# A change to a kernel

A Trainium2 kernel in raw Bass. Each change is traced through the code before it is run; then its result is given, and at the end why.

## The inputs

From the reference program:

~~~python
kernel_name = 'mk_hybrid_d1_jaxref_r4_cbfbf7'
_drawn_inputs = setup_inputs
def setup_inputs(seed: int=0):
    np.random.seed(seed)
    _w = jnp.asarray
    def _L0_attn_a_setup():
        import jax, jax.numpy as jnp
        import numpy as np
        D_MODEL = 256
        N_HEAD = 16
        SEQ = 512
        BATCH = 2
        key = jax.random.key(seed)
        x = jax.random.normal(key, (BATCH, SEQ, D_MODEL), dtype=jnp.float32)
        return {'x': x}
    _L0_attn_a_in = _L0_attn_a_setup()
    def _L0_attn_b_setup():
        import jax, jax.numpy as jnp
        import numpy as np
        B, S, D = (4, 512, 256)
        GAMMA = 1.0
        key = jax.random.key(seed)
        ks = jax.random.split(key, 9)
        scale = 1.0 / np.sqrt(D)
        return {'x': jax.random.normal(ks[0], (B, S, D), dtype=jnp.float32), 'Wq': jax.random.normal(ks[1], (D, D), dtype=jnp.float32) * scale, 'bq': jax.random.normal(ks[2], (D,), dtype=jnp.float32) * 0.01, 'Wk': jax.random.normal(ks[3], (D, D), dtype=jnp.float32) * scale, 'bk': jax.random.normal(ks[4], (D,), dtype=jnp.float32) * 0.01, 'Wv': jax.random.normal(ks[5], (D, D), dtype=jnp.float32) * scale, 'bv': jax.random.normal(ks[6], (D,), dtype=jnp.float32) * 0.01, 'Wo': jax.random.normal(ks[7], (D, D), dtype=jnp.float32) * scale, 'bo': jax.random.normal(ks[8], (D,), dtype=jnp.float32) * 0.01}
    _L0_attn_b_in = _L0_attn_b_setup()
    def _L0_ffn_setup():
        import jax, jax.numpy as jnp
        import numpy as np
        B, T, D, F_FF, E, K = (8, 512, 256, 1024, 8, 2)
        key = jax.random.key(seed)
        ks = jax.random.split(key, 6)
        s = 1.0 / np.sqrt(D)
        return {'x': jax.random.normal(ks[0], (B, T, D), jnp.float32), 'Wr': jax.random.normal(ks[1], (D, E), jnp.float32) * s, 'W1': jax.random.normal(ks[2], (E, D, F_FF), jnp.float32) * s, 'b1': jax.random.normal(ks[3], (E, F_FF), jnp.float32) * 0.01, 'W2': jax.random.normal(ks[4], (E, F_FF, D), jnp.float32) * (1.0 / np.sqrt(F_FF)), 'b2': jax.random.normal(ks[5], (E, D), jnp.float32) * 0.01}
    _L0_ffn_in = _L0_ffn_setup()
    _d = {'L0_attn_a_x': _L0_attn_a_in['x'], 'L0_attn_b_Wq': _L0_attn_b_in['Wq'], 'L0_attn_b_bq': _L0_attn_b_in['bq'], 'L0_attn_b_Wk': _L0_attn_b_in['Wk'], 'L0_attn_b_bk': _L0_attn_b_in['bk'], 'L0_attn_b_Wv': _L0_attn_b_in['Wv'], 'L0_attn_b_bv': _L0_attn_b_in['bv'], 'L0_attn_b_Wo': _L0_attn_b_in['Wo'], 'L0_attn_b_bo': _L0_attn_b_in['bo'], 'L0_ffn_Wr': _L0_ffn_in['Wr'], 'L0_ffn_W1': _L0_ffn_in['W1'], 'L0_ffn_b1': _L0_ffn_in['b1'], 'L0_ffn_W2': _L0_ffn_in['W2'], 'L0_ffn_b2': _L0_ffn_in['b2']}
    _x0 = _d['L0_attn_a_x']
    _d['L0_attn_a_x'] = jax.random.normal(jax.random.fold_in(jax.random.key(seed), 1), (2, 2048, 256), dtype=_x0.dtype)
    del _x0
    return _d
def setup_inputs(seed=0):
    import zlib
    import numpy as np
    out = dict(_drawn_inputs(seed))
    spreads = {}
    factors = {'L0_attn_b_bv': 7.633, 'L0_attn_b_bo': 8.0, 'L0_ffn_b1': 8.0, 'L0_ffn_b2': 6.736}
    for name, (base, spread) in spreads.items():
        noise = np.random.default_rng([zlib.crc32(name.encode()), seed]).standard_normal(out[name].shape)
        drawn = base * np.exp(spread * noise) if base else spread * noise
        out[name] = jnp.asarray(drawn.astype(out[name].dtype))
    for name, factor in factors.items():
        out[name] = (out[name] * factor).astype(out[name].dtype)
    return out
~~~

## The kernel

This version passes the check below. Parts that the changes do not touch are left out, as marked.

~~~python
from contextlib import ExitStack
import numpy as np
import concourse.bass as bass
from concourse import mybir
F32 = mybir.dt.float32
F32R = mybir.dt.float32r
F16 = mybir.dt.float16
U32 = mybir.dt.uint32
I32 = mybir.dt.int32
ALU = mybir.AluOpType
ACT = mybir.ActivationFunctionType
AX = mybir.AxisListType
P = 128
EPS = 1e-5
NB, S, D = 2, 2048, 256
TILES = S // P
CHUNK = 512
CHUNKS = S // CHUNK
# ... lines 19 to 23 left out
E, F = 8, 1024
FT = F // P
TOPK = 2
class Program:
    def __init__(self, nc, ctx, args):
# ... lines 29 to 38 left out
        self.stats = sb("stats", [P, TILES, 6], F32)
# ... lines 40 to 45 left out
    def sb(self, ctx):
        return lambda name, shape, dt: ctx.enter_context(self.nc.sbuf_tensor(name, shape, dt))
    def ps(self, ctx):
        return lambda name, shape, dt: ctx.enter_context(self.nc.psum_tensor(name, shape, dt))
# ... lines 50 to 57 left out
class Norm:
    CHAIN = 11
    def __init__(self, pr, st, b):
        self.pr, self.b = pr, b
        self.s_stats, self.s_aggr, self.s_chain = pr.sems(st, f"stats{b}", f"aggr{b}", f"newton{b}")
    def stats(self, dve, t):
        dve.bn_stats(self.pr.stats[:, t, :], self.pr.x[:, self.b * TILES + t, :]).then_inc(self.s_stats, 1)
    def rest(self, dve):
        pr, b = self.pr, self.b
        for t in range(TILES):
            dve.wait_ge(self.s_stats, t + 1)
            dve.bn_aggr(pr.mv[:, b, t, :], pr.stats[:, t, :]).then_inc(self.s_aggr, 1)
        dve.wait_ge(self.s_aggr, TILES)
        v, y, a, c = pr.vare[:], pr.rstd[:, b, :], pr.newton[:, 0, :], pr.newton[:, 1, :]
        dve.tensor_scalar(v, pr.mv[:, b, :, 1], EPS, None, ALU.add).then_inc(self.s_chain, 1)
        dve.wait_ge(self.s_chain, 1)
        dve.tensor_scalar(y.bitcast(I32), v.bitcast(I32), -0.5, float(0x5F3759DF), ALU.mult, ALU.add)\
           .then_inc(self.s_chain, 1)
        for i in range(3):
            dve.wait_ge(self.s_chain, 3 * i + 2)
            dve.scalar_tensor_tensor(out=a, in0=v, scalar=-0.5, in1=y, op0=ALU.mult, op1=ALU.mult).then_inc(self.s_chain, 1)
            dve.wait_ge(self.s_chain, 3 * i + 3)
            dve.tensor_tensor(c, a, y, ALU.mult).then_inc(self.s_chain, 1)
            dve.wait_ge(self.s_chain, 3 * i + 4)
            dve.scalar_tensor_tensor(out=y, in0=c, scalar=1.5, in1=y, op0=ALU.add, op1=ALU.mult).then_inc(self.s_chain, 1)
        dve.wait_ge(self.s_chain, self.CHAIN)
    def whole(self, dve):
        for t in range(TILES):
            self.stats(dve, t)
        self.rest(dve)
def setup(pr):
    nc = pr.nc
    s_x, s_w, s_zero, s_made, s_turned = pr.sems("setup", "x", "w", "zero", "made", "turned")
# ... lines 91 to 125 left out
def head_attention(pr, b):
    nc, x = pr.nc, pr.x
    st = f"a{b}"
    with ExitStack() as ctx:
# ... lines 130 to 143 left out
        turned = scores[:].bitcast(F16)
        heads_out = ps(f"{st}_out", [P, 2, CHUNK], F32)
        norm = Norm(pr, st, b) if b == 0 else None
# ... lines 147 to 151 left out
        steps, group_end = [], []
        for c in range(CHUNKS):
            for g in range(GROUPS):
                for kt in range(TPC * (c + 1)):
                    steps.append((c, g, kt))
                group_end.append(len(steps))
        masked = []
        for n, (c, g, kt) in enumerate(steps):
            if kt >= TPC * c:
                masked += [2 * n, 2 * n + 1]
        masks_by = [sum(1 for u in masked if u <= i) for i in range(2 * len(steps))]
# ... lines 163 to 165 left out
        with nc.Block() as block:
            @block.vector
            def _(dve):
                dve.memset(fixed[:].bitcast(F32), 0.0).then_inc(s_zero, 1)
                if norm is not None:
                    norm.whole(dve)
                for t in range(TILES + 2):
# ... lines 173 to 181 left out
                    if t >= 2:
# ... lines 183 to 187 left out
                        src = turned[:, 3 + u % 3, :].rearrange("p (r n) -> p r n", r=PAIRS)
                        dve.tensor_copy(view[0:64, :, 0, :], src[0:64]).then_inc(s_efix, 1)
                        dve.tensor_copy(view[64:128, :, 1, :], src[64:128]).then_inc(s_efix, 1)
                for i, (c, g) in enumerate((c, g) for c in range(CHUNKS) for g in range(GROUPS)):
# ... lines 192 to 204 left out
                    if i == 4:
                        next_norm.whole(dve)
            @block.scalar
            def _(act):
                for t in range(TILES + 2):
# ... lines 210 to 217 left out
                    if t >= 2:
                        u = t - 2
                        act.wait_ge(s_tmov, u + 1)
                        act.activation(moving[:, :, u * P:(u + 1) * P],
                                       turned[:, u % 3, :].rearrange("p (r n) -> p r n", r=PAIRS), ACT.Copy).then_inc(s_emov, 1)
                for n, (c, g, kt) in enumerate(steps):
# ... lines 224 to 245 left out
            def _(pe):
                for t in range(TILES):
# ... lines 248 to 253 left out
                    for split, bank, turned_tile in ((split_m, t % 3, s_tmov), (split_f, 3 + t % 3, s_tfix)):
                        for r in range(PAIRS):
                            mm = pe.transpose(turned[:, bank, r * P:(r + 1) * P],
# ... lines 257 to 264 left out
                def products(n):
                    c, g, kt = steps[n]
# ... lines 267 to 282 left out
                for n, (c, g, kt) in enumerate(steps):
# ... lines 284 to 288 left out
                            pe.wait_ge(s_exp, u - SR + 1)
                        for h in range(2):
                            head = 4 * g + 2 * a + h
                            mm = pe.matmul(scores[:, 2 * (u % SR) + h, 0:w], fixed[:, head, kt * P:(kt + 1) * P],
                                           moving[:, head // 2, q0:q0 + w], start=True, stop=True)
                        mm.then_inc(s_scores, 1)
                    if n >= 1:
                        products(n - 1)
                    if turned_groups < len(group_end) and n == group_end[turned_groups] + 2:
                        turn_out(turned_groups)
                        turned_groups += 1
                products(len(steps) - 1)
                for i in range(turned_groups, len(group_end)):
                    turn_out(i)
class NormedColumns:
    RING = 4
    def __init__(self, pr, st, sb, banks):
        self.pr, self.banks = pr, banks
        self.xn = sb(f"{st}_xn", [P, self.RING, D], F32)
        self.hi = sb(f"{st}_xhi", [P, KD, S], F32R)
        self.lo = sb(f"{st}_xlo", [P, KD, S], F32R)
        self.s_xn, self.s_turn, self.s_hi, self.s_lo = pr.sems(st, "xn", "turn", "xhi", "xlo")
    def bank(self, use):
        return self.banks[use % len(self.banks)].rearrange("p (k n) -> p k n", k=KD)
    def norm(self, dve, use, b, pair):
        if use >= self.RING // 2:
            dve.wait_ge(self.s_turn, use - self.RING // 2 + 1)
        for i in range(2):
            t = 2 * pair + i
            dve.tensor_scalar(self.xn[:, (2 * use + i) % self.RING, :], self.pr.x[:, b * TILES + t, :],
                              self.pr.mv[:, b, t, 0:1], self.pr.rstd[:, b, t:t + 1], ALU.subtract, ALU.mult)\
               .then_inc(self.s_xn, 1)
    def turn(self, pe, use):
        n = len(self.banks)
        if use >= n:
            pe.wait_ge(self.s_lo, use - n + 1)
        pe.wait_ge(self.s_xn, 2 * use + 2)
        for i in range(2):
            for k in range(KD):
                mm = pe.transpose(self.bank(use)[:, k, i * P:(i + 1) * P],
                                  self.xn[:, (2 * use + i) % self.RING, k * P:(k + 1) * P], self.pr.ident[:])
        mm.then_inc(self.s_turn, 1)
    def high(self, act, use, pair):
        act.wait_ge(self.s_turn, use + 1)
        act.activation(self.hi[:, :, 2 * P * pair:2 * P * (pair + 1)], self.bank(use), ACT.Copy).then_inc(self.s_hi, 1)
    def low(self, dve, use, pair):
        dve.wait_ge(self.s_hi, use + 1)
        cols = slice(2 * P * pair, 2 * P * (pair + 1))
        dve.tensor_tensor(self.lo[:, :, cols], self.bank(use), self.hi[:, :, cols].bitcast(F32), ALU.subtract)\
           .then_inc(self.s_lo, 1)
def split_product(pe, out, fixed_hi, fixed_lo, moving_hi, moving_lo, first, last):
    pe.matmul(out, fixed_hi, moving_hi, start=first, stop=False)
    pe.matmul(out, fixed_hi, moving_lo, start=False, stop=False)
    return pe.matmul(out, fixed_lo, moving_hi, start=False, stop=last)
def add_columns(pr, st, turn_bank, b=0):
    s_turned, s_added = pr.sems(st, "result_turned", "result_added")
    def tensor(pe, c, half, result, s_result):
        n = c * (TPC // 2) + half
        pe.wait_ge(s_result, KD * (c + 1))
        if n >= 1:
            pe.wait_ge(s_added, n)
        for t in range(2):
            for k in range(KD):
                q = (2 * half + t) * P
                mm = pe.transpose(turn_bank[:, (t * KD + k) * P:(t * KD + k + 1) * P], result[:, k, q:q + P], pr.ident[:])
        mm.then_inc(s_turned, 1)
    def vector(dve, c, half):
        n = c * (TPC // 2) + half
        dve.wait_ge(s_turned, n + 1)
        xv = pr.x[:, b * TILES + c * TPC + 2 * half:b * TILES + c * TPC + 2 * half + 2, :]
        dve.tensor_tensor(xv, xv, turn_bank[:].rearrange("p (t d) -> p t d", t=2), ALU.add).then_inc(s_added, 1)
    return tensor, vector, s_turned, s_added
def mixture(pr, layer):
    nc = pr.nc
    st = f"f{layer}"
    with ExitStack() as ctx:
        sb, ps = pr.sb(ctx), pr.ps(ctx)
        raw1 = sb(f"{st}_raw1", [P, TOPK, KD, F], F32)
        raw2 = sb(f"{st}_raw2", [P, TOPK, FT, D], F32)
        w1h = sb(f"{st}_w1h", [P, TOPK, KD, F], F32R)
# ... lines 369 to 375 stand in the diff
        ysb = sb(f"{st}_y", [P, KD, CHUNK], F32)
        xp = sb(f"{st}_xp", [P, 4, D], F32)
        BR = TOPK * (FT + KD)
        brow = sb(f"{st}_brow", [BR, P], F32)
        bcol = sb(f"{st}_bcol", [P, NB, BR], F32)
        b2w = sb(f"{st}_b2w", [P, NB, 2, KD], F32)
        pooled = sb(f"{st}_pooled", [P, KD], F32)
        logits = sb(f"{st}_logits", [1, E], F32)
        best = sb(f"{st}_best", [1, 8], F32)
        best_i = sb(f"{st}_best_i", [1, NB, 8], U32)
        gate = sb(f"{st}_gate", [1, 8], F32)
        gates = sb(f"{st}_gates", [P, NB, TOPK], F32)
        hps = ps(f"{st}_h", [P, 2, CHUNK], F32)
        yps = ps(f"{st}_ypsum", [P, 2 * KD, CHUNK], F32)
        misc = ps(f"{st}_misc", [P, CHUNK], F32)
        side = ps(f"{st}_side", [P, CHUNK], F32)
        cols = NormedColumns(pr, st, sb, [side[:]])
        norms = {b: Norm(pr, st, b) for b in range(NB)}
        (s_xp, s_sum, s_pooled, s_logit, s_logits, s_best, s_besti, s_diff, s_tanh, s_gate, s_spread, s_gates,
         s_b2w, s_bturn, s_bcol) = pr.sems(
            st, "xp", "sum", "pooled", "logit", "logits", "best", "besti", "diff", "tanh", "gate", "spread", "gates",
            "b2w", "bturn", "bcol")
        s_braw, s_wh, s_wl, s_h, s_gelu, s_hh, s_hl, s_used, s_y = pr.sems(
            st, "braw", "wh", "wl", "h", "gelu", "hh", "hl", "used", "y")
        s_raw = pr.sems(st, "raw1_0", "raw2_0", "raw1_1", "raw2_1")
        add_tensor, add_vector, s_rturned, s_added = add_columns(pr, st, misc)
        CS = TOPK * FT
        BS = CHUNKS * CS
        steps = [(q, c, e, j) for q in range(NB) for c in range(CHUNKS) for e in range(TOPK) for j in range(FT)]
        WP = 16
        def part(i):
            e, w, k = i // 8, (i % 8) // 4, i % 4
            if w == 0:
                views = [m[:, e, :, 256 * k:256 * k + 256] for m in (raw1, w1h, w1l)]
# ... lines 410 to 415 stand in the diff
            c, a = divmod(at, CS)
            last_batch = q == NB - 1
            if not (last_batch and c == CHUNKS - 1):
                first = {7: 0, 10: 1}
                pair = lambda i: (q, 2 * (c + 1) + i) if c < CHUNKS - 1 else (q + 1, i)
                for f, i in first.items():
# ... lines 422 to 450 stand in the diff
            def _(sp):
                for q in range(NB):
                    sp.wait_ge(s_besti, q + 1)
                    for e in range(TOPK):
                        n = sp.value_load(best_i[0:1, q, e:e + 1], min_val=0, max_val=E - 1)
                        if q >= 1:
                            sp.wait_ge(s_wl, WP * (q - 1) + 8 * e + 4)
                        sp.dma_start(raw1[:, e], pr.W1[bass.ds(n, 1)].rearrange("o (k p) f -> p (o k) f", p=P)).then_inc(s_raw[2 * e], 16)
                        if q >= 1:
                            sp.wait_ge(s_bturn, q)
                        sp.dma_start(brow[FT * e:FT * e + FT, :], pr.b1[bass.ds(n, 1)].rearrange("o (j p) -> (o j) p", p=P)).then_inc(s_braw, 16)
                        o = TOPK * FT + KD * e
                        sp.dma_start(brow[o:o + KD, :], pr.b2[bass.ds(n, 1)].rearrange("o (k p) -> (o k) p", p=P)).then_inc(s_braw, 16)
                        if q >= 1:
                            sp.wait_ge(s_wl, WP * (q - 1) + 8 * e + 8)
                        sp.dma_start(raw2[:, e], pr.W2[bass.ds(n, 1)].rearrange("o (j p) d -> p (o j) d", p=P)).then_inc(s_raw[2 * e + 1], 16)
# ... lines 467 to 476 stand in the diff
                        q, t = what
                        pe.wait_ge(s_xp, TILES * q + t + 1)
                        if t == 0 and q >= 1:
                            pe.wait_ge(cols.s_lo, use[0])
                        for k in range(KD):
# ... lines 482 to 501 stand in the diff
                        pe.wait_ge(s_wl, WP * q + 8 * e + j // 2 + 1)
                    if e == 0 and j == 0:
                        pe.wait_ge(cols.s_lo, (TILES // 2) * q + 2 * (c + 1))
                    if n >= 2:
                        pe.wait_ge(s_gelu, n - 1)
                    for k in range(KD):
                        mm = split_product(pe, hps[:, n % 2, :], w1h[:, e, k, j * P:(j + 1) * P], w1l[:, e, k, j * P:(j + 1) * P],
                                           cols.hi[:, k, c * CHUNK:(c + 1) * CHUNK], cols.lo[:, k, c * CHUNK:(c + 1) * CHUNK],
                                           k == 0, k == KD - 1)
                    mm.then_inc(s_h, 1)
                def down(n):
                    q, c, e, j = steps[n]
                    chunk = CHUNKS * q + c
                    if c == 0:
                        pe.wait_ge(s_wl, WP * q + 8 * e + 4 + j // 2 + 1)
                    if e == 0 and j == 0 and chunk >= 2:
                        pe.wait_ge(s_y, KD * (chunk - 1))
                    pe.wait_ge(s_hl, n + 1)
                    for k in range(KD):
                        mm = split_product(pe, yps[:, KD * (chunk % 2) + k, :], w2h[:, e, j, k * P:(k + 1) * P],
                                           w2l[:, e, j, k * P:(k + 1) * P], hh[:, n % HR, :], hl[:, n % HR, :],
                                           e == 0 and j == 0, e == TOPK - 1 and j == FT - 1)
# ... lines 524 to 534 stand in the diff
                    if n < len(steps):
                        for work in beside(n):
                            do(*work)
                for half in range(2):
                    add_tensor(pe, NB * CHUNKS - 1, half, ysb, s_y)
            @block.scalar
            def _(act):
                use = [0]
                def do(kind, what):
                    if kind == "turn":
                        cols.high(act, use[0], what[1])
                        use[0] += 1
                    elif kind == "route":
                        act.wait_ge(s_diff, what + 1)
                        act.activation(gate[0:1, 2:3], gate[0:1, 0:1], ACT.Tanh, scale=0.5).then_inc(s_tanh, 1)
                        act.activation(gate[0:1, 3:4], gate[0:1, 0:1], ACT.Tanh, scale=-0.5).then_inc(s_tanh, 1)
                    elif kind == "weights":
                        q, i = what
                        arrived, (raw, hi, lo) = part(i)
                        act.wait_ge(arrived, 16 * (q + 1))
                        if q >= 1:
                            last = (q - 1) * BS + (CHUNKS - 1) * CS + FT * (i // 8 + 1)
                            act.wait_ge(s_h if i % 8 < 4 else s_used, last)
                        act.activation(hi, raw, ACT.Copy).then_inc(s_wh, 1)
                for work in before:
                    do(*work)
                for n, (q, c, e, j) in enumerate(steps):
                    if c == 0 and e == 0 and j == 0:
                        act.wait_ge(s_bcol, q + 1)
                    act.wait_ge(s_h, n + 1)
                    if n >= HR:
                        act.wait_ge(s_hl, n - HR + 1)
                    act.activation(gel[:, n % HR, :], hps[:, n % 2, :], ACT.Gelu, bias=bcol[:, q, FT * e + j:FT * e + j + 1])\
                       .then_inc(s_gelu, 1)
                    for work in beside(n):
                        do(*work)
            @block.vector
            def _(dve):
                normed, lows = [0], [0]
                def do(kind, what):
                    if kind == "norm":
                        q, pair = what
                        cols.norm(dve, normed[0], q, pair)
# ... lines 578 to 600 stand in the diff
                        dve.max(best[:], logits[:]).then_inc(s_best, 1)
# ... lines 602 to 611 stand in the diff
                        q = what
                        dve.wait_ge(s_bturn, q + 1)
                        dve.tensor_copy(bcol[:, q, :], side[:, 0:BR]).then_inc(s_bcol, 1)
                        dve.wait_ge(s_bcol, q + 1)
                        dve.wait_ge(s_gates, q + 1)
                        o = TOPK * FT
                        dve.tensor_scalar(b2w[:, q, 0, :], bcol[:, q, o:o + KD], gates[:, q, 0:1], None, ALU.mult).then_inc(s_b2w, 1)
                        dve.wait_ge(s_b2w, 2 * q + 1)
                        dve.scalar_tensor_tensor(out=b2w[:, q, 1, :], in0=bcol[:, q, o + KD:o + 2 * KD], scalar=gates[:, q, 1:2],
                                                 in1=b2w[:, q, 0, :], op0=ALU.mult, op1=ALU.add).then_inc(s_b2w, 1)
                    elif kind == "weights":
                        q, i = what
                        arrived, (raw, hi, lo) = part(i)
                        dve.wait_ge(s_wh, WP * q + i + 1)
                        dve.tensor_tensor(lo, raw, hi.bitcast(F32), ALU.subtract).then_inc(s_wl, 1)
                def result(chunk):
                    q = chunk // CHUNKS
                    dve.wait_ge(s_used, (chunk + 1) * CS)
                    dve.wait_ge(s_b2w, 2 * (q + 1))
                    if chunk >= 1:
                        dve.wait_ge(s_rturned, (TPC // 2) * chunk)
                    for k in range(KD):
                        dve.tensor_scalar(ysb[:, k, :], yps[:, KD * (chunk % 2) + k, :], b2w[:, q, 1, k:k + 1], None, ALU.add)\
                           .then_inc(s_y, 1)
                for work in before:
                    do(*work)
                for n, (q, c, e, j) in enumerate(steps):
                    dve.wait_ge(s_gelu, n + 1)
                    if n >= HR:
                        dve.wait_ge(s_used, n - HR + 1)
                    dve.tensor_scalar(hh[:, n % HR, :], gel[:, n % HR, :], gates[:, q, e:e + 1], None, ALU.mult).then_inc(s_hh, 1)
                    dve.wait_ge(s_hh, n + 1)
# ... lines 644 to 653 stand in the diff
                for half in range(2):
                    add_vector(dve, NB * CHUNKS - 1, half)
class DistanceWeights:
    def __init__(self, pr, ctx):
        nc = pr.nc
        sb = pr.sb(ctx)
        self.hi, self.lo = {}, {}
        for name in ("q", "k", "vo"):
            self.hi[name] = sb(f"w{name}_hi", [P, KD, D], F32R)
            self.lo[name] = sb(f"w{name}_lo", [P, KD, D], F32R)
        s_w, s_vturn, s_vcol, s_vo, s_bvo, s_vo32, s_hi, s_lo, s_bias = pr.sems(
            "dw", "w", "vturn", "vcol", "vo", "bvo", "vo32", "hi", "lo", "bias")
        with ExitStack() as tmp:
            tsb, ps = pr.sb(tmp), pr.ps(tmp)
            raw = {n: tsb(f"w{n}_raw", [P, KD, D], F32) for n in ("q", "k", "v", "o", "vo")}
            vcol = tsb("wv_turned", [P, KD, D], F32)
            turn = ps("dw_turn", [P, KD, D], F32)
            prod = ps("dw_prod", [P, KD, D], F32)
            bias = ps("dw_bias", [P, KD], F32)
            block = tmp.enter_context(nc.Block())
            @block.sync
            def _(sp):
                for n, w in (("v", pr.Wv), ("o", pr.Wo), ("q", pr.Wq), ("k", pr.Wk)):
                    sp.dma_start(raw[n][:], w.rearrange("(k p) n -> p k n", p=P)).then_inc(s_w, 16)
            @block.tensor
            def _(pe):
                pe.wait_ge(s_w, 64)
                for r in range(KD):
                    for k in range(KD):
                        mm = pe.transpose(turn[:, k, r * P:(r + 1) * P], raw["v"][:, r, k * P:(k + 1) * P], pr.ident[:])
                mm.then_inc(s_vturn, 1)
                pe.wait_ge(s_vcol, 1)
                for r in range(KD):
                    for k in range(KD):
                        mm = pe.matmul(prod[:, r, :], vcol[:, k, r * P:(r + 1) * P], raw["o"][:, k, :],
                                       start=(k == 0), stop=(k == KD - 1))
                mm.then_inc(s_vo, 1)
                for m in range(KD):
                    for k in range(KD):
                        mm = pe.matmul(bias[:, m:m + 1], raw["o"][:, k, m * P:(m + 1) * P], pr.bias_b[:, 2, k:k + 1],
                                       start=(k == 0), stop=(k == KD - 1))
                mm.then_inc(s_bvo, 1)
            @block.vector
            def _(dve):
                dve.wait_ge(s_vturn, 1)
                dve.tensor_copy(vcol[:], turn[:]).then_inc(s_vcol, 1)
                dve.wait_ge(s_vo, 1)
                dve.tensor_copy(raw["vo"][:], prod[:]).then_inc(s_vo32, 1)
                dve.wait_ge(s_vo32, 1)
                dve.wait_ge(s_w, 64)
                for n in ("q", "k", "vo"):
                    dve.tensor_copy(self.hi[n][:], raw[n][:]).then_inc(s_hi, 1)
                for i, n in enumerate(("q", "k", "vo")):
                    dve.wait_ge(s_hi, i + 1)
                    dve.tensor_tensor(self.lo[n][:], raw[n][:], self.hi[n][:].bitcast(F32), ALU.subtract).then_inc(s_lo, 1)
                dve.wait_ge(s_bvo, 1)
                dve.tensor_tensor(pr.bvo[:], bias[:], pr.bias_b[:, 3, :], ALU.add).then_inc(s_bias, 1)
def distance_weights(pr, ctx):
    return DistanceWeights(pr, ctx)
def distance_attention(pr, b, w):
    nc = pr.nc
    st = f"b{b}"
    with ExitStack() as ctx:
        sb, ps = pr.sb(ctx), pr.ps(ctx)
        hi = {n: sb(f"{st}_{n}hi", [P, KD, S], F32R) for n in "qk"}
        lo = {n: sb(f"{st}_{n}lo", [P, KD, S], F32R) for n in "qk"}
        vhi = sb(f"{st}_vhi", [P, TILES, D], F32R)
        vlo = sb(f"{st}_vlo", [P, TILES, D], F32R)
        qsq = sb(f"{st}_qsq", [P, S], F32)
        nksq = sb(f"{st}_nksq", [P, TILES], F32)
        banks = ps(f"{st}_banks", [P, 3, CHUNK], F32)
        outs = ps(f"{st}_outs", [P, 2 * KD, CHUNK], F32)
        misc = ps(f"{st}_misc", [P, CHUNK], F32)
        with ExitStack() as part:
            psb = pr.sb(part)
            cols = NormedColumns(pr, st, psb, [banks[:, i, :] for i in range(3)])
            qk32 = psb(f"{st}_qk32", [P, 2, KD, CHUNK], F32)
            square = psb(f"{st}_square", [P, 2, KD, CHUNK], F32)
            s_v, s_vhi, s_vlo, s_p, s_p32, s_phi, s_plo, s_sq, s_len, s_lenc = pr.sems(
                st, "v", "vhi", "vlo", "p", "p32", "phi", "plo", "sq", "len", "lenc")
            tasks = [(n, c) for n in "kq" for c in range(CHUNKS)]
            with nc.Block() as block:
                @block.tensor
                def _(pe):
                    for u in range(TILES // 2):
                        cols.turn(pe, u)
# ... lines 740 to 804 left out
                def _(dve):
                    for u in range(TILES // 2 + 1):
                        if u < TILES // 2:
                            cols.norm(dve, u, b, u)
                        if u >= 1:
                            cols.low(dve, u - 1, u - 1)
# ... lines 811 to 833 left out
        with ExitStack() as part:
# ... lines 835 to 846 left out
            add_tensor, add_vector, s_rturned, s_added = add_columns(pr, st, misc, b)
            next_norm = Norm(pr, st, 1 - b)
            steps = [(c, kt) for c in range(CHUNKS) for kt in range(TILES)]
            def summed(n):
                return (TILES - 1) * (n // TILES) + max(n % TILES, 1)
            with nc.Block() as block:
                @block.tensor
                def _(pe):
                    def scores(n):
                        c, kt = steps[n]
# ... lines 857 to 863 left out
                    def values(n):
                        c, kt = steps[n]
# ... lines 866 to 879 left out
                    LAG = 3
                    for n in range(len(steps) + LAG):
                        if n < len(steps):
                            scores(n)
                        if n >= LAG:
                            values(n - LAG)
                        c, at = divmod(n, TILES)
                        if 1 <= c < CHUNKS and at == 3:
                            denominator(c - 1)
                        if 1 <= c < CHUNKS and at in (7, 9):
                            add_tensor(pe, c - 1, (at - 7) // 2, ysb, s_y)
# ... lines 891 to 894 left out
                def _(act):
# ... lines 896 to 901 left out
                    for n, (c, kt) in enumerate(steps):
# ... lines 903 to 909 left out
                    second(len(steps) - 1)
                @block.gpsimd
                def _(pool):
                    done = 0
                    for n, (c, kt) in enumerate(steps):
# ... lines 915 to 927 left out
                def _(dve):
# ... lines 929 to 948 left out
                    for n in range(len(steps) + 1):
                        if n < len(steps):
                            c, kt = steps[n]
# ... lines 952 to 959 left out
                        c, at = divmod(n, TILES)
                        if 8 <= n < 8 + TILES:
                            next_norm.stats(dve, n - 8)
                        if n == 8 + TILES:
                            next_norm.rest(dve)
                        if 1 <= c < CHUNKS and at == 4:
                            result(c - 1)
                        if 1 <= c < CHUNKS and at in (7, 9):
                            add_vector(dve, c - 1, (at - 7) // 2)
                    result(CHUNKS - 1)
                    for half in range(2):
                        add_vector(dve, CHUNKS - 1, half)
# ... lines 972 to 998 left out
def kernel(**inputs):
# ... lines 1000 to 1003 left out
    for name in _INS:
        a = np.ascontiguousarray(inputs[name])
        arrays[f"in_{name}"] = a
        args.append(nc.dram_tensor(f"in_{name}", a.shape, mybir.dt.from_np(a.dtype), kind="ExternalInput").ap())
    args.append(nc.dram_tensor("out_0", (NB, S, D), F32, kind="ExternalOutput").ap())
# ... lines 1009 to 1011 left out
~~~

## The check

Each version is built for the chip and then run in the instruction-level simulator with its race detector on. The run must end, and the outputs must be finite and agree with the reference within bounds. A version can fail by a data race, a semaphore race, a deadlock, NaN or inf, wrong values, a read of memory that it has not written, or a refusal by the build. The simulator fills memory that was never written with NaN and refuses most reads of bytes that still belong to an earlier tile.

## Change 1, to the kernel above

~~~diff
--- before.py
+++ after.py
@@ -369,7 +369,7 @@
         w1l = sb(f"{st}_w1l", [P, TOPK, KD, F], F32R)
         w2h = sb(f"{st}_w2h", [P, TOPK, FT, D], F32R)
         w2l = sb(f"{st}_w2l", [P, TOPK, FT, D], F32R)
-        HR = 3
+        HR, LAG = 4, 3
         gel = sb(f"{st}_gelu", [P, HR, CHUNK], F32)
         hh = sb(f"{st}_hh", [P, HR, CHUNK], F32R)
         hl = sb(f"{st}_hl", [P, HR, CHUNK], F32R)
@@ -410,6 +410,7 @@
             else:
                 views = [m[:, e, 2 * k:2 * k + 2, :] for m in (raw2, w2h, w2l)]
             return s_raw[2 * e + w], views
+        sums = (29, 30, 31, 32, 33, 34)
         def beside(n):
             q, at = divmod(n, BS)
             work = []
@@ -422,29 +423,33 @@
                     if f <= a <= f + 2:
                         work.append((("norm", "turn", "low")[a - f], pair(i)))
             if not last_batch:
-                if 29 <= at <= 36:
-                    work += [("sum", (q + 1, 2 * (at - 29))), ("sum", (q + 1, 2 * (at - 29) + 1))]
-                if at == 37:
-                    work.append(("route", q + 1))
-                if at == 44:
-                    work.append(("gates", q + 1))
-                if at == 47:
-                    work.append(("biases", q + 1))
+                if at < 16:
+                    work.append(("stats", (1, at)))
+                if at == 16:
+                    work.append(("norms", 1))
+                if at in sums:
+                    work += [("xp", (q + 1, t)) for t in range(3 * sums.index(at), min(3 * sums.index(at) + 3, TILES))]
+                if at - 1 in sums:
+                    work += [("sum", (q + 1, t)) for t in range(3 * sums.index(at - 1), min(3 * sums.index(at - 1) + 3, TILES))]
+                work += [(kind, q + 1) for kind, when in
+                         (("pool", 37), ("logits", 38), ("route", 39), ("gate", 44), ("spread", 45), ("gates", 46),
+                          ("turn_biases", 47), ("biases", 48)) if at == when]
                 if 56 <= at:
                     work.append(("weights", (q + 1, at - 56)))
-                if at == 20:
-                    work.append(("norms", 1))
             else:
-                if at == 20:
+                if at < 16:
+                    work.append(("stats", (0, at)))
+                if at == 16:
                     work.append(("norms", 0))
             if at < 8:
                 work.append(("weights", (q, 8 + at)))
             return work
         before = []
         for t in range(TILES):
-            before.append(("sum", (0, t)))
-        before += [("route", 0), ("norm", (0, 0)), ("norm", (0, 1)), ("turn", (0, 0)), ("low", (0, 0)),
-                   ("turn", (0, 1)), ("low", (0, 1)), ("gates", 0), ("biases", 0)]
+            before += [("xp", (0, t)), ("sum", (0, t))]
+        before += [("pool", 0), ("logits", 0), ("route", 0), ("norm", (0, 0)), ("norm", (0, 1)), ("turn", (0, 0)),
+                   ("low", (0, 0)), ("turn", (0, 1)), ("low", (0, 1)), ("gate", 0), ("spread", 0), ("gates", 0),
+                   ("turn_biases", 0), ("biases", 0)]
         before += [("weights", (0, i)) for i in range(8)]
         with nc.Block() as block:
             @block.sync
@@ -467,10 +472,12 @@
             @block.tensor
             def _(pe):
                 use = [0]
+                routed, turned = [0], [0]
                 def do(kind, what):
                     if kind == "turn":
-                        if use[0] == 0:
-                            pe.wait_ge(s_logits, 1)
+                        pe.wait_ge(s_logits, routed[0])
+                        if turned[0]:
+                            pe.wait_ge(s_bcol, turned[0])
                         cols.turn(pe, use[0])
                         use[0] += 1
                     elif kind == "sum":
@@ -482,20 +489,22 @@
                             mm = pe.matmul(side[:, k:k + 1], xp[:, t % 4, k * P:(k + 1) * P], pr.ones[:, 0:1],
                                            start=(t == 0 and k == 0), stop=(t == TILES - 1), skip_group_check=True)
                         mm.then_inc(s_sum, 1)
-                    elif kind == "route":
+                    elif kind == "logits":
                         pe.wait_ge(s_pooled, what + 1)
                         for k in range(KD):
                             mm = pe.matmul(side[0:1, 0:E], pooled[:, k:k + 1], pr.wr[:, k, :], start=(k == 0), stop=(k == KD - 1))
                         mm.then_inc(s_logit, 1)
-                    elif kind == "gates":
+                        routed[0] += 1
+                    elif kind == "spread":
                         pe.wait_ge(s_gate, what + 1)
                         pe.wait_ge(cols.s_lo, use[0])
                         pe.wait_ge(s_logits, what + 1)
                         pe.matmul(side[:, 0:TOPK], pr.ones[0:1, :], gate[0:1, 4:4 + TOPK], start=True, stop=True).then_inc(s_spread, 1)
-                    elif kind == "biases":
+                    elif kind == "turn_biases":
                         pe.wait_ge(s_braw, 4 * 16 * (what + 1))
                         pe.wait_ge(s_gates, what + 1)
                         pe.transpose(side[:, 0:BR], brow[:], pr.ident[0:BR, 0:BR]).then_inc(s_bturn, 1)
+                        turned[0] += 1
                 def up(n):
                     q, c, e, j = steps[n]
                     if c == 0:
@@ -524,11 +533,11 @@
                     mm.then_inc(s_used, 1)
                 for work in before:
                     do(*work)
-                for n in range(len(steps) + 2):
+                for n in range(len(steps) + LAG):
                     if n < len(steps):
                         up(n)
-                    if n >= 2:
-                        down(n - 2)
+                    if n >= LAG:
+                        down(n - LAG)
                     chunk, at = divmod(n, CS)
                     if 1 <= chunk < NB * CHUNKS and at in (4, 6):
                         add_tensor(pe, chunk - 1, (at - 4) // 2, ysb, s_y)
@@ -578,23 +587,25 @@
                         normed[0] += 1
                     elif kind == "low":
                         q, pair = what
-                        if q >= 1:
-                            pass
                         cols.low(dve, lows[0], pair)
                         lows[0] += 1
+                    elif kind == "stats":
+                        norms[what[0]].stats(dve, what[1])
                     elif kind == "norms":
-                        norms[what].whole(dve)
-                    elif kind == "sum":
+                        norms[what].rest(dve)
+                    elif kind == "xp":
                         q, t = what
                         n = TILES * q + t
                         if n >= 4:
                             dve.wait_ge(s_sum, n - 3)
                         dve.tensor_scalar(xp[:, t % 4, :], pr.x[:, q * TILES + t, :], pr.mv[:, q, t, 0:1],
                                           pr.rstd[:, q, t:t + 1], ALU.subtract, ALU.mult).then_inc(s_xp, 1)
-                    elif kind == "route":
+                    elif kind == "pool":
                         q = what
                         dve.wait_ge(s_sum, TILES * (q + 1))
                         dve.tensor_scalar(pooled[:], side[:, 0:KD], 1.0 / S, None, ALU.mult).then_inc(s_pooled, 1)
+                    elif kind == "route":
+                        q = what
                         dve.wait_ge(s_logit, q + 1)
                         dve.tensor_copy(logits[:], side[0:1, 0:E]).then_inc(s_logits, 1)
                         dve.wait_ge(s_logits, q + 1)
@@ -602,10 +613,12 @@
                         dve.wait_ge(s_best, q + 1)
                         dve.max_index(best_i[:, q, :], best[:], logits[:]).then_inc(s_besti, 1)
                         dve.tensor_tensor(gate[0:1, 0:1], best[0:1, 0:1], best[0:1, 1:2], ALU.subtract).then_inc(s_diff, 1)
-                    elif kind == "gates":
+                    elif kind == "gate":
                         q = what
                         dve.wait_ge(s_tanh, 2 * (q + 1))
                         dve.tensor_scalar(gate[0:1, 4:6], gate[0:1, 2:4], 0.5, 0.5, ALU.mult, ALU.add).then_inc(s_gate, 1)
+                    elif kind == "gates":
+                        q = what
                         dve.wait_ge(s_spread, q + 1)
                         dve.tensor_copy(gates[:, q, :], side[:, 0:TOPK]).then_inc(s_gates, 1)
                     elif kind == "biases":
@@ -644,10 +657,10 @@
                     dve.scalar_tensor_tensor(out=hl[:, n % HR, :], in0=gel[:, n % HR, :], scalar=gates[:, q, e:e + 1],
                                              in1=hh[:, n % HR, :].bitcast(F32), op0=ALU.mult, op1=ALU.subtract).then_inc(s_hl, 1)
                     chunk, at = divmod(n, CS)
-                    if chunk >= 1 and at == 2:
+                    if chunk >= 1 and at == 3:
                         result(chunk - 1)
-                    if chunk >= 1 and at in (4, 6):
-                        add_vector(dve, chunk - 1, (at - 4) // 2)
+                    if chunk >= 1 and at in (5, 6):
+                        add_vector(dve, chunk - 1, at - 5)
                     for work in beside(n):
                         do(*work)
                 result(NB * CHUNKS - 1)
~~~

### Trace

1. Hunks in order.
- `HR` 3 to 4 and `LAG` = 3: rings `gel`, `hh`, `hl` take 4 slots.
- `sums` added. `beside` spreads the work: "stats" at 0..15, "norms" at 16, "xp" at 29..34, "sum" at 30..35, and "pool" to "biases" at 37..48. `before` is split the same way.
- PE: `turn` waits on `s_logits` and `s_bcol` through `routed` and `turned`. Kinds "logits", "spread" and "turn_biases" are renamed.
- PE loop: `down` trails by `LAG`.
- DVE: kinds "stats", "norms" (now `rest`), "xp", "pool", "route", "gate" and "gates".
- DVE loop: `result` at 3, `add_vector` at 5 and 6.

2. Constants: CHUNKS is 4. `TPC` is CHUNK/P = 4 and KD is D/P = 2; CS is TOPK * FT = 16, BS = 64 and there are 128 steps.

3. Space. Growth is 3 x 2048 = 6144 bytes per partition. The raw and weight tensors take 6 x 16384 = 98304, the rings 24576, `ysb` and `xp` 8192, `brow` 512, `xn` 4096, `cols.hi` and `cols.lo` 32768, and small tensors 376. The sum is 168824. `pr.x` adds 32768, giving 201592. The other `pr` tensors (`stats`, `mv`, `ident`, `ones`) look like about 2 KiB, so roughly 203700 against about 208 KiB. The `DistanceWeights` tensors are 6 x 2048 = 12288. If they were live in a mixture, the total would be near 215980 and would not fit. The caller that decides their lifetime is left out. Printed `distance_attention` is their only consumer, so this stays an open risk, not a finding.

4. Rings. DVE at n writes slot n % 4 after `dve.wait_ge(s_used, n - HR + 1)`, so n = 4 waits for 1, which is `down(0)`, the last reader of slot 0. ACT writes `gel` slot n % 4 after `s_hl` >= n-3, so `hl(n-4)` has read it. Is there a cycle? `down(n-4)` is issued in PE trip n-1, before `up(n)`. `up(n)` needs only `s_gelu` >= n-1. At n = 127, `down(123)` is in trip 126. The tail trips 128..130 issue `down(125)` to `down(127)`. No cycle.

5. Results. For chunk 1, DVE at n = 19 waits `s_used` >= 16. `down(15)` is in PE trip 18, which needs gelu up to 16 only. At n = 18 the old position would also have depended on trip 18; 19 is safe. `add_tensor` in trip 20 needs `s_y` >= 2, produced at DVE 19. Half 1 in trip 22 needs `s_added` >= 1, produced at DVE 21; its `add_vector` is at DVE 22. `down(32)` waits `s_y` >= 2 before reusing the first pair of `yps` banks, long satisfied. `misc` alternates through `s_turned` and `s_added`.

6. Does the later `down` break weight replacement? ACT at n = 60 waits `s_used` >= 56; `down(55)` is in trip 58, which needs no gelu beyond 57. ACT at n = 68 waits for 64; `down(63)` is in trip 66. DVE writes the low parts only after `s_wh`. `up(64)` needs `s_wl` 17, made at 56, and `up(72)` needs 25, made at 64. All close.

7. `xp` ring of 4 in q = 0. At 29 tiles 0..2 are written. At 30 DVE writes tiles 3..5: tile 4 waits `s_sum` >= 17 and tile 5 waits 18. PE trip 30 sums tiles 0..2, needing `s_xp` 17..19, all from DVE 29. At 31 tile 8 waits 21, given by sum of tile 4 in trip 31, whose `s_xp` came at 30. The last are tile 15 at 34 and its sum at 35. All sixteen appear once. In `before`, each `xp` is next to its `sum`.

8. Bank `side`. Turns in q = 0 are at 8, 11, 24, 27, 40, 43, 56 and 59, with lows one later. The first sum, trip 30, waits `cols.s_lo` >= `use[0]`, the low at 28. Pool at 37 waits `s_sum` >= 32. Logits, trip 38, overwrite only after `s_pooled` 2. Route at 39 copies them, and the turn at 40 waits `s_logits` 2 because `routed[0]` was raised at 38. Spread, trip 45, waits for the low at 44 and for `s_gate`. Gates are copied at 46. `turn_biases` at 47 waits `s_gates` 2. Biases are copied at 48, and the turn at 56 waits `s_bcol` 2 through `turned[0]`. In `before`, `turned` is 0 while nothing has been bias-turned; the turn at 8 waits for `s_bcol` 1. Every reader is separated from the next PE write.

9. Routing waits. ACT at 39 waits `s_diff` 2, which DVE sends at 39 after gelu 39, already issued by ACT. DVE 39 needs PE trip 38, which needs DVE 37. DVE 44 needs both tanh results. PE trip 45 needs DVE 44, and DVE 46 needs trip 45. Sync's `s_besti` 2 arrives at 39. Its `s_wl` waits 4..16 are met by n = 7 and `s_bturn` 1 by `before`, so trip 47's `s_braw` 128 arrives without a circle. No deadlock.

10. Statistics of batch 1: written at 0..15 of q = 0, reduced at 16 by `rest`, which waits for each `s_stats` and ends at `CHAIN`. First use is `xp` at 29. `x` of batch 1 is not modified in q = 0. Good.

11. Statistics of batch 0 in q = 1 read `x` tile t at n = 64+t. Chunk 3's adds are at 69 (tiles 12, 13) and 70 (tiles 14, 15), before the reads at 76..79, so the values are final. Is completion ordered? `add_vector` at 70 waits `s_turned` 8, and PE sent that after `s_added` >= 7, so tiles 0..13 are known complete. For earlier tiles: tile 0 at 64 was added at 21, and chunk 1's turns already required it.

12. Tiles 14 and 15 depend on `s_added` 8, next awaited by PE at trip 84. The old position, 20, was covered by that wait. Is the read at 78 unordered? Between, DVE executes `hh(71)` and onward, each followed by `dve.wait_ge(s_hh, n + 1)`, plus `s_used` >= 75 at 78, which rests on `hl(74)`. The Trainium skill's PSUM page gives the VectorE queue as strict FIFO, and its VectorE page says the next op does not start until the pipe empties, but also that this DRAIN is not a data-visibility fence. The stale case measured there is consecutive ops, removed by one intervening DVE op or a semaphore; here many ops and completed waits on later DVE instructions intervene. That closes it on the chip; a detector demanding that exact semaphore is a residual risk.

13. `pr.stats` is rewritten at 64 after batch 1's `rest` at 16 waited `s_aggr` 16. `mv[0]` and `rstd[0]` are rewritten at 80, after their batch 0 readers, which DVE's own later `s_hh` waits cover. Q = 1 norms read index 1. Clear.

14. Weighing: no cycle, overlap or missing writer was found. The riskiest new access is `bn_stats` of tiles 14 and 15 at n = 78 and 79, closed by the own-engine `s_hh` waits after the add. The second risk is SBUF space if the distance weights are resident. The forecast is a pass.

Verdict before the run: it passes the check (chance of passing: 79 in 100).

### Result

The version passed the check.

## Why change 1 passed

A near version failed with a data race:

~~~text
PsumBankConflict: PSUM bank conflict (core 0): DVE READ(f0_side) and the earlier PE WRITE(f0_side) both use PSUM bank 7, partitions 0-31, and nothing orders them: the earlier instruction is PE instruction #3830 and engine DVE is only synchronized with PE instructions through #3820.
Prior Instruction I-9174 :  PE Matmult out=[dt.float32@f0_side_set+384:[[512, 128], [1, 128]]] in=[dt.float32@ident_set:[[128, 128], [1, 128]], dt.float32@f0_xn_set+896:[[1024, 128], [1, 128]]] start_tensor_calc=True stop_tensor_calc=True is_transpose=True tile_size=(128, 128) tile_position=(0, 0)  update:S[f0_turn]++1
[cut]
~~~

From that version to this one:

~~~diff
--- before.py
+++ after.py
@@ -433,6 +433,6 @@
                     work += [("sum", (q + 1, t)) for t in range(3 * sums.index(at - 1), min(3 * sums.index(at - 1) + 3, TILES))]
                 work += [(kind, q + 1) for kind, when in
-                         (("pool", 37), ("logits", 38), ("route", 39), ("gate", 41), ("spread", 42), ("gates", 43),
-                          ("turn_biases", 45), ("biases", 46)) if at == when]
+                         (("pool", 37), ("logits", 38), ("route", 39), ("gate", 44), ("spread", 45), ("gates", 46),
+                          ("turn_biases", 47), ("biases", 48)) if at == when]
                 if 56 <= at:
                     work.append(("weights", (q + 1, at - 56)))
~~~

The easiest place to break is the single PSUM bank `side`, shared by column turns, pooling, logits, spread gates and bias turns. The schedule protects the gates: a `turn` waits for `s_logits`, `s_bcol`, `s_xn` and an earlier `s_lo`, never for `s_gates`, so no turn may follow "spread" on PE until some wait of PE covers the DVE copy in "gates".

In batch 0 the turns fall at 40 and 43, with lows at 41 and 44. Here "spread" is at 45. It waits `pe.wait_ge(cols.s_lo, use[0])`, so the low at 44 has read the bank. The copy is at 46, "turn_biases" at 47 waits for `s_gates`, and the next turn, at 56, waits for `s_bcol` 2.

The near version put "spread" at 42 and "gates" at 43. PE's turn at 43 then needed nothing from the gates copy, and `beside` lists turns before gates. The message fits: its PE write is a transpose that updates `f0_turn`. Its `xn` offset 896 is ring slot 3, k = 1, and its output offset 384 is k = 1, i = 1. Both suit use 7, the turn at 43. The cut message does not name the DVE reader, but the counts do: DVE at 43 has waited for gelu 43 and so for the last matmul of `up(43)`, the six matmuls of `down(40)` and the four transposes of the turn come next, and 3820 + 10 = 3830. The only DVE read of `side` at 43 is the gates copy.

That version's "turn_biases" at 45 also lacked a wait on the low at 44; not run to that point. The rule, ordering by bank, comes from the message and the Trainium skill's PSUM page.

The trace in hindsight. The forecast was right. Step 8 decided it: it placed spread after the low at 44, the gates copy at 46 and the bias turn behind `s_gates`. It did not spell out that a turn has no wait on `s_gates`, the fact the near version exposes.

Step 4 is false in "`up(n)` needs only `s_gelu` >= n-1": `up` also waits on `s_wl` when c is 0, and on `cols.s_lo` at e = 0, j = 0. The conclusion stands.

Step 3 rested on left-out lines. The result settles that the space suffices in the real arrangement. Step 12's doubt about `bn_stats` at 78 and 79 is settled for the detector only; the chip is not settled by it. Step 14 ranked that access riskiest, while the near version broke in `side`.

To carry over. When work sharing one PSUM bank is split over pipeline steps, list every writer and reader of the bank by step, and check that each write waits, directly or through a chain of semaphores, for the preceding reader. A later step number alone is not such a wait.
